# A change to a kernel

A Trainium2 kernel in Tile for eight cores. Each change is traced through the code before it is run; then its result is given, and at the end why.

## The inputs

From the reference program:

~~~python
kernel_name = 'mk_adaln_d1_jaxref_r4_eddf33'
~~~

The reference program's inputs, by name, type and shape, before any split over the cores:

~~~text
L0_attn_x: bfloat16 [16, 1024, 256]
L0_attn_q_w: bfloat16 [256, 256]
L0_attn_q_b: bfloat16 [256]
L0_attn_k_w: bfloat16 [256, 256]
L0_attn_k_b: bfloat16 [256]
L0_attn_v_w: bfloat16 [256, 256]
L0_attn_v_b: bfloat16 [256]
L0_attn_o_w: bfloat16 [256, 256]
L0_attn_o_b: bfloat16 [256]
L0_ffn_w_gate: bfloat16 [704, 256]
L0_ffn_w_up: bfloat16 [704, 256]
L0_ffn_w_down: bfloat16 [256, 704]
L0_c: bfloat16 [16, 256]
L0_wmod: bfloat16 [256, 1536]
~~~

## The kernel

This version passes the check below. Parts that the changes do not touch are left out, as marked.

~~~python
import numpy as np
import concourse.bass as bass
import concourse.tile as tile
from concourse import mybir
from contextlib import ExitStack
F32 = mybir.dt.float32
BF = mybir.dt.bfloat16
F16 = mybir.dt.float16
I32 = mybir.dt.int32
I16 = mybir.dt.int16
ACT = mybir.ActivationFunctionType
OP = mybir.AluOpType
X = mybir.AxisListType.X
D, H, HD, S, I = 256, 16, 16, 1024, 704
CR = 63
# ... lines 16 to 24 left out
def _consts(nc):
# ... lines 26 to 28 left out
    hi = ali.astype(np.float16)
    lo = (ali - hi.astype(np.float32)).astype(np.float16)
    kaug = np.zeros((2, 2, 16, 8, 512), np.float16)
    qaug = np.zeros((2, 16, 8, 512), np.float16)
    for h in range(H):
        for c in range(2):
            kaug[c, h % 2, 0, h // 2] = hi[h, 512 * c:512 * c + 512]
            kaug[c, h % 2, 1, h // 2] = lo[h, 512 * c:512 * c + 512]
# ... lines 37 to 41 left out
    B = -60000.0
    msk = np.stack([np.where(f > p, B, 0.0), np.where(f > p + 64, B, 0.0),
                    np.where(p > f, B, 0.0), np.where(p + 64 > f, B, 0.0)], 1)
    msk = np.concatenate([msk, msk], 0).astype(np.float16)
    i64 = np.concatenate([np.eye(64), np.eye(64)], 0).astype(np.float16)
    c = {}
    c["kaug"] = nc.inline_tensor(kaug, name="c_kaug")
    c["qaug"] = nc.inline_tensor(qaug, name="c_qaug")
    c["msk"] = nc.inline_tensor(msk, name="c_msk")
    c["i64"] = nc.inline_tensor(i64, name="c_i64")
    c["id32"] = nc.inline_tensor(np.eye(128, dtype=np.float32), name="c_id32")
    c["id16"] = nc.inline_tensor(np.eye(128, dtype=np.float16), name="c_id16")
    c["nid16"] = nc.inline_tensor((-np.eye(128)).astype(np.float16), name="c_nid16")
    return c
def kernel(tc, ins, outs):
    nc = tc.nc
    V, G, A, PE, SP = nc.vector, nc.gpsimd, nc.scalar, nc.tensor, nc.sync
    consts = _consts(nc)
    x_in, c_in = ins["L0_attn_x"], ins["L0_c"]
    out = outs[0]
    with ExitStack() as es:
# ... lines 63 to 72 stand in the diff
        cs = cp.tile([2, D], BF, name="cs")
        SP.dma_start(cs[:], c_in[:, :])
        xs = []
        for b in range(2):
            xt = cp.tile([128, 8, D], BF, name=f"xt{b}")
            xs.append(xt)
        def load_x(b, q):
            SP.dma_start(xs[b][:, 4 * q:4 * q + 4, :], x_in[b, 512 * q:512 * q + 512, :].rearrange("(t p) f -> p t f", p=128))
        load_x(0, 0)
        wm = cp.tile([128, 2, 6 * D], BF, name="wm")
        A.dma_start(wm[:], ins["L0_wmod"].rearrange("(k p) f -> p k f", p=128))
        id32 = cp.tile([128, 128], F32, name="id32")
        id16 = cp.tile([128, 128], F16, name="id16")
        nid16 = cp.tile([128, 128], F16, name="nid16")
        msk = cp.tile([128, 4, 128], F16, name="msk")
        i64 = cp.tile([128, 64], F16, name="i64")
        A.dma_start(id32[:], consts["id32"][:, :])
# ... lines 90 to 96 stand in the diff
        for i, nm in enumerate(("q", "k", "v")):
            SP.dma_start(bcol[:, i, :], ins[f"L0_attn_{nm}_b"].rearrange("(k p) -> p k", p=128))
        SP.dma_start(nid16[:], consts["nid16"][:, :])
        SP.dma_start(msk[:], consts["msk"][:, :, :])
        SP.dma_start(i64[:], consts["i64"][:, :])
        idb = cp.tile([128, 128], BF, name="idb")
        V.tensor_copy(idb[:], id16[:])
        zero = cp.tile([128, 136], F16, name="zero")
        V.memset(zero[:], 0.0)
        QA, KA, VA = {}, {}, {}
        def alloc_attn(b, c):
            qa = bp.tile([128, 8, 512], F16, name="QA", bufs=2)
            ka = bp.tile([128, 8, 512], F16, name="KA", bufs=3)
            va = bp.tile([128, 4, H, HD + 1], F16, name="VA", bufs=4)
            for j in range(2):
                SP.dma_start(qa[64 * j + 48:64 * j + 64, :, :], consts["qaug"][j, :, :, :])
                SP.dma_start(ka[64 * j + 48:64 * j + 64, :, :], consts["kaug"][c, j, :, :, :])
            G.memset(va[:, :, :, HD:HD + 1], 1.0)
            QA[b, c], KA[b, c], VA[b, c] = qa, ka, va
        ct = cp.tile([2, D], F32, name="ct")
        A.activation(ct[:], cs[:], ACT.Tanh, scale=0.5)
        V.scalar_tensor_tensor(ct[:], ct[:], 1.0, cs[:], op0=OP.add, op1=OP.mult)
        c2 = ct
        V.tensor_scalar(c2[:], ct[:], 128.0, None, op0=OP.mult)
        sT = cp.tile([128, 2, 2], F32, name="sT")
        p0 = ps([128, 2, 2])
        for k in range(2):
            PE.transpose(p0[:, k, :], c2[:, 128 * k:128 * k + 128], id32[0:2, 0:2])
        V.tensor_copy(sT[:], p0[:])
        sH = cp.tile([128, 2, 2], F16, name="sH")
        sL = cp.tile([128, 2, 2], F16, name="sL")
        V.tensor_copy(sH[:], sT[:])
        V.tensor_sub(sL[:], sT[:], sH[:])
        modT = cp.tile([128, 4, 2], F32, name="modT")
        for m in range(4):
            p0 = ps([128, 2])
            n = 0
            for k in range(2):
                for s_ in (sH, sL):
                    PE.matmul(p0[:], lhsT=wm[:, k, 128 * m:128 * m + 128], rhs=s_[:, k, :], start=n == 0, stop=n == 3)
                    n += 1
            V.tensor_scalar(modT[:, m, :], p0[:], 1.0 / 256, 1.0 if m >= 2 else 0.0, op0=OP.mult, op1=OP.add)
        ones = cp.tile([128, 128], F16, name="ones")
        V.memset(ones[:], 1.0)
        wT = {}
        def load_wT(nm):
            t = cp.tile([128, 2, D], BF, name=f"w{nm}T")
            p0 = ps([128, 2, D], BF)
            for k in range(2):
                for m in range(2):
                    PE.transpose(p0[:, k, 128 * m:128 * m + 128], wns[nm][:, m, 128 * k:128 * k + 128], idb[:])
            if nm == "q":
                A.activation(t[:], p0[:], ACT.Copy, scale=0.25)
            else:
                A.activation(t[:], p0[:], ACT.Copy)
# ... lines 152 to 154 left out
        bc32 = cp.tile([128, 3, 2], F32, name="bc32")
        V.tensor_copy(bc32[:], bcol[:])
        V.tensor_scalar(bc32[:, 0, :], bcol[:, 0, :], 0.25, None, op0=OP.mult)
        def ln_acc(mv, tiles, a, e):
            for i in range(a, e):
                st6 = wp.tile([128, 6], F32, name="st6", bufs=4)
                V.bn_stats(st6[:], tiles[i])
                V.bn_aggr(mv[:, i, :], st6[:])
        def ln_fin(mv, nt):
# ... lines 164 to 166 left out
            nb = wp.tile([128, 4], F32, name="lnb")
            V.tensor_scalar(v[:, :nt], mv[:, :nt, 1], 1e-5, None, op0=OP.add)
            V.tensor_scalar(y[:, :nt].bitcast(I32), v[:, :nt].bitcast(I32), 1, None, op0=OP.logical_shift_right)
            V.tensor_scalar(y[:, :nt].bitcast(I32), y[:, :nt].bitcast(I32), -1.0, float(0x5F3759DF), op0=OP.mult, op1=OP.add)
            for _ in range(3):
                V.tensor_tensor(a[:, :nt], y[:, :nt], y[:, :nt], op=OP.mult)
                V.scalar_tensor_tensor(a[:, :nt], a[:, :nt], -0.5, v[:, :nt], op0=OP.mult, op1=OP.mult)
                V.scalar_tensor_tensor(y[:, :nt], a[:, :nt], 1.5, y[:, :nt], op0=OP.add, op1=OP.mult)
            V.scalar_tensor_tensor(nb[:, :nt], mv[:, :nt, 0], -1.0, y[:, :nt], op0=OP.mult, op1=OP.mult)
            return y, nb
        qk_ready = set()
        used = [0, 0]
        def acq(k=0):
            while used[k] >= 2:
                yield
            used[k] += 1
        def rel(k=0):
            used[k] -= 1
        def qkv(b, hf):
            sc = nc.dram_tensor(f"sc{b}{hf}", [2, 2, 256, 512], F16)
            tl = [xs[b][:, 4 * hf + t, :] for t in range(4)]
            mv = wp.tile([128, 4, 2], F32, name="mv", bufs=4)
            ln_acc(mv, tl, 0, 2)
            yield
            ln_acc(mv, tl, 2, 4)
# ... lines 192 to 213 stand in the diff
            for nm, dst, i in (("k", KA[b, hf], 1), ("q", QA[b, hf], 0)):
                for m in range(2):
                    hi = wp.tile([128, 512], F16, name="hi", bufs=3)
                    lo = wp.tile([128, 512], F16, name="lo", bufs=3)
                    yield from acq()
                    p0 = ps([128, 512])
                    nn = 0
                    for s_ in (hH, hL):
                        for k in range(2):
                            PE.matmul(p0[:], lhsT=wT[nm][:, k, 128 * m:128 * m + 128], rhs=s_[:, k, :], start=nn == 0, stop=nn == 3)
                            nn += 1
# ... lines 225 to 238 stand in the diff
                p0 = ps([128, 2, D])
                for t in range(2):
                    for k in range(2):
                        o = 128 * (2 * t2 + t)
                        PE.matmul(p0[:, t, :], lhsT=hH[:, k, o:o + 128], rhs=wT["v"][:, k, :], start=k == 0, stop=k == 1)
                yield
                A.activation(VA[b, hf][:, 2 * t2:2 * t2 + 2, :, 0:HD], p0[:].rearrange("p t (h d) -> p t h d", d=HD), ACT.Copy)
                rel()
                yield
            qk_ready.add((b, hf))
        def max_ops(b, c, g):
            qa = QA[b, c]
            W = c + 1
            mx = wp.tile([128, 2, 4, W], F32, name=f"mx{c}", bufs=4)
            out_ = []
# ... lines 254 to 272 stand in the diff
                    V.tensor_copy(m16[:], mx[:].rearrange("p j t w -> p (j t w)"))
                else:
# ... lines 275 to 287 stand in the diff
            mx = wp.tile([128, 2, 2, 4, W], F32, name=f"mx{c}")
            for g2 in range(2):
                g = 2 * gg + g2
                for t in range(4):
                    for cc in range(W):
                        nk = 512 if cc < c else 128 * (t + 1)
                        for j in range(2):
                            o = 64 * j
                            p0 = xp.tile([128, 512], F32, name="xps")
                            last = cc == c
                            PE.matmul(p0[:, :nk], lhsT=qa[o:o + CR, g, 128 * t:128 * t + 128], rhs=KA[b, cc][o:o + CR, g, 0:nk],
                                      start=True, stop=not last, tile_position=(o, 0), skip_group_check=True)
                            if last:
                                for u in range(2):
                                    PE.matmul(p0[:, nk - 128 + 64 * u:nk - 64 + 64 * u], lhsT=msk[o:o + 64, 2 + u, :], rhs=i64[o:o + 64, :],
                                              start=False, stop=u == 1, tile_position=(o, 0), skip_group_check=True)
                            V.tensor_reduce(mx[:, j, g2, t, cc:cc + 1], p0[:, :nk], axis=X, op=OP.max)
            m16 = wp.tile([128, 16], F16, name="m16")
            if c == 0:
                V.tensor_copy(m16[:], mx[:].rearrange("p j g t w -> p (j g t w)"))
            else:
                V.tensor_tensor(m16[:].rearrange("p (j g t) -> p j g t", j=2, g=2), mx[:, :, :, :, 0], mx[:, :, :, :, 1], op=OP.max)
            pT = ps([16, 128])
            PE.matmul(pT[:], lhsT=m16[:], rhs=nid16[:], start=True, stop=True)
            mT = wp.tile([16, 128], F16, name="mT")
            V.tensor_copy(mT[:], pT[:])
            for j in range(2):
                SP.dma_start(qa[64 * j + CR:64 * j + CR + 1, 2 * gg:2 * gg + 2, :], mT[8 * j:8 * j + 8, :])
        Os, Ps, Abs = {}, {}, {}
        def qk_exp(b, c, g, kt):
            qa = QA[b, c]
            q0 = max(0, 128 * kt - 512 * c)
            n = 512 - q0
            ka = KA[b, kt // 4]
            kc = 128 * (kt % 4)
            sts = [stp.tile([128, 512], F32, name="sps") for j in range(2)]
            for j in range(2):
                o = 64 * j
                PE.matmul(sts[j][:, :n], lhsT=ka[o:o + 64, g, kc:kc + 128], rhs=qa[o:o + 64, g, q0:512],
                          start=True, stop=kt < 4 * c, tile_position=(o, 0), skip_group_check=True)
            if kt >= 4 * c:
                for u in range(2):
                    for j in range(2):
                        o = 64 * j
                        PE.matmul(sts[j][:, 64 * u:64 * u + 64], lhsT=msk[o:o + 64, u, :], rhs=i64[o:o + 64, :], start=False,
                                  stop=u == 1, tile_position=(o, 0), skip_group_check=True)
            pj = []
            for j in range(2):
                P = pp.tile([128, 512], BF, name="P")
                A.activation(P[:, :n], sts[j][:, :n], ACT.Exp)
                pj.append(P)
            Ps[b, c, g, kt] = pj
        def pv(b, c, g, kt):
            q0 = max(0, 128 * kt - 512 * c)
            if kt == 0:
                O = op.tile([128, 4, 2, HD + 1], F32, name="O")
                Os[b, c, g] = O
                PE.matmul(O[:].rearrange("p a b c -> p (a b c)"), lhsT=zero[:, 0:128], rhs=zero[:, 0:136], start=True, stop=False, skip_group_check=True)
            O = Os[b, c, g]
            pj = Ps.pop((b, c, g, kt))
            for j in range(2):
                for qt in range(q0 // 128, 4):
                    off = 128 * qt - q0
                    PE.matmul(O[:, qt, j, :], lhsT=pj[j][:, off:off + 128], rhs=VA[b, kt // 4][:, kt % 4, 2 * g + j, :],
                              start=False, stop=kt == 4 * c + qt, skip_group_check=True)
            if kt == 4 * c + 3:
                Ab = Abs[b, c]
                R = wp.tile([128, 4, 2], F32, name="R")
                V.reciprocal(R[:], O[:, :, :, HD])
                V.tensor_tensor(Ab[:, :, 32 * g:32 * g + 32].rearrange("p t (j d) -> p t j d", j=2), O[:, :, :, 0:HD],
# ... lines 358 to 396 stand in the diff
            yield
        NW = 2 * 88 * 2 + 6 * 32
        wall = cp.tile([128, 8, NW], F16, name="wall")
        def ffn_weights():
            wmine = cp.tile([128, NW], F16, name="wmine")
            G.memset(wmine[:], 0.0)
            for i, nm in enumerate(("gate", "up")):
                wn = wp.tile([88, D], BF, name="fwn")
                SP.dma_start(wn[:], ins[f"L0_ffn_w_{nm}"][:, :])
                wq = wp.tile([88, D], F16, name="fwq")
                yield from quant32(wn[:].rearrange("p (a e) -> p a e", e=16), wq[:].rearrange("p (a e) -> p a e", e=16), 88, 16)
                yield from acq()
                p0 = ps([128, 2, 88], F16)
                for k in range(2):
                    PE.transpose(p0[:, k, :], wq[:, 128 * k:128 * k + 128], id16[:88, :88])
                yield
                V.tensor_copy(wmine[:, 176 * i:176 * i + 176], p0[:].rearrange("p k n -> p (k n)"))
                rel()
                yield
# ... lines 416 to 422 stand in the diff
                P = 128 if k < 5 else 64
                PE.transpose(p0[:P, k, :], wq[:, 128 * k:128 * k + P], id16[:32, :32])
            yield
            V.tensor_copy(wmine[:, 352:352 + 160], p0[:, 0:5, :].rearrange("p k n -> p (k n)"))
            V.tensor_copy(wmine[:64, 512:544], p0[:64, 5, :])
            rel()
            yield
            stack = ExitStack()
            cc = stack.enter_context(tc.collective(replica_groups=[list(range(8))], shared_outs=[wall[:]], sems=1))
            (recv,) = cc.sems
            yield
            cc.remote_dma_broadcast_einops(wall[:], wmine[:], remote_sem=recv, repeat="R p f -> S p R f")
            for _ in range(12):
                yield
            cc.wait_inc(recv, 16, acquire=[wall[:]])
            stack.close()
            wall_ok[0] = True
            yield
        wall_ok = [False]
        def w_gu(i, k, q):
# ... lines 443 to 450 stand in the diff
            G.tensor_copy(sL32[:], sL[:])
            for k in range(2):
                for b in range(2):
                    G.tensor_scalar(sHB[:, k, b, :], ones[:], sH32[:, k, b:b + 1], None, op0=OP.mult)
                    G.tensor_scalar(sLB[:, k, b, :], ones[:], sL32[:, k, b:b + 1], None, op0=OP.mult)
            for b in range(2):
                for sec, nm in ((2, "ga"), (3, "sb"), (4, "cb"), (5, "gb")):
                    yield from acq()
                    p0 = ps([128, D])
                    n = 0
                    for k in range(2):
                        for s_ in (sHB, sLB):
                            PE.matmul(p0[:], lhsT=s_[:, k, b, :], rhs=wm[:, k, D * sec:D * sec + D], start=n == 0, stop=n == 3)
                            n += 1
                    yield
                    t = cp.tile([128, D], F32, name=f"{nm}{b}")
                    if nm == "sb":
                        A.activation(t[:], p0[:], ACT.Copy, scale=1.0 / 256)
# ... lines 469 to 476 stand in the diff
                        V.tensor_scalar(mg[:], mg[:], 0.25, None, op0=OP.max)
                        V.scalar_tensor_tensor(t[:], sg[:], -1.0, mg[:], op0=OP.add, op1=OP.mult)
                    rowmod[nm, b] = t
                    rel()
                    yield
            yield from acq()
            load_wT("o")
            rel()
            obr = cp.tile([1, D], BF, name="obr")
            SP.dma_start(obr[:], ins["L0_attn_o_b"][:].unsqueeze(0))
            one1 = cp.tile([1, 128], BF, name="one1")
            V.memset(one1[:], 1.0)
            bvB = cp.tile([128, 2, 128], BF, name="bvB")
            for k in range(2):
                G.tensor_scalar(bvB[:, k, :], ones[:], bc32[:, 2, k:k + 1], None, op0=OP.mult)
            yield from acq()
            pbo = ps([128, D])
            PE.matmul(pbo[:], lhsT=one1[:], rhs=obr[:], start=True, stop=False)
# ... lines 495 to 510 stand in the diff
                woG.append((hi, lo))
                yield
        def bcn(t, n):
            return t[:].unsqueeze(1).broadcast_to([128, n, D])
        def ffn(b, c, t0, n, pa=None, bk=0):
# ... lines 516 to 548 stand in the diff
            G.tensor_tensor(h2[:, :n], h2[:, :n], bcn(rowmod["sb", b], n), op=OP.add)
# ... lines 550 to 556 stand in the diff
            for t in range(n):
# ... lines 558 to 564 stand in the diff
            ym = bp.tile([128, 2, D], BF, name="ym", bufs=4)
            yms[b, c, t0] = ym
            hhs = {}
            def gu(t):
                hh = wp.tile([128, I], F16, name="hh", bufs=4)
                hhs[t] = hh
                for q in range(4):
                    yield from acq(bk)
                    pg = pa([128, 2, 176])
                    for i in range(2):
                        for k in range(2):
                            PE.matmul(pg[:, i, :].rearrange("p (r n) -> p r n", r=2), lhsT=xT[:, t, k, :], rhs=w_gu(i, k, q), start=k == 0, stop=k == 1)
                    yield
                    th = wp.tile([128, 176], F32, name="th")
                    A.activation(th[:], pg[:, 0, :], ACT.Tanh, scale=0.5)
                    V.scalar_tensor_tensor(th[:], th[:], 1.0, pg[:, 0, :], op0=OP.add, op1=OP.mult)
                    V.tensor_tensor(hh[:, 176 * q:176 * q + 176], th[:], pg[:, 1, :], op=OP.mult)
# ... lines 582 to 588 stand in the diff
                for k in range(6):
# ... lines 590 to 598 stand in the diff
                p0 = pa([128, D])
                for k in range(6):
# ... lines 601 to 609 stand in the diff
                yield from rest(0)
            else:
                a, e = gu(1), rest(0)
                while a or e:
                    if a and next(a, 1):
                        a = None
                    if e and next(e, 1):
                        e = None
                    yield
                yield from rest(1)
            ready.append((b, c, t0, n))
        yms, ready = {}, []
        def gathers():
            while True:
                if not ready:
                    yield
                    continue
                b, c, t0, ns = ready.pop(0)
                ym = yms[b, c, t0]
                every = nc.dram_tensor(f"ev{b}{c}{t0}", [8, 128, ns * D], BF)
                stack = ExitStack()
                cc = stack.enter_context(tc.collective(replica_groups=[list(range(8))], shared_outs=[every[:, :, :]], sems=1))
                (recv,) = cc.sems
                yield
                cc.remote_dma_broadcast_einops(every[:, :, :], ym[:, :ns, :].rearrange("p t f -> p (t f)"), remote_sem=recv, repeat="R p f -> S R p f")
                for _ in range(10 if not tail[0] else 0):
                    yield
                cc.wait_inc(recv, 16, acquire=[every[:, :, :]])
                stack.close()
                r0 = 512 * c + 128 * t0
                for r in range(8):
                    SP.dma_start(out[2 * r + b, r0:r0 + 128 * ns, :].rearrange("(t p) f -> p t f", p=128), every[r, :, :].rearrange("p (t f) -> p t f", f=D))
                yield
        tail = [False]
        def run(*gens):
            for g_ in gens:
                yield from g_
        def waitfor(cond):
            while not cond():
                yield
        def lazy(f, *a):
            yield from f(*a)
        steps = [(b, c, g, kt) for b in range(2) for c in range(2) for g in range(8) for kt in range(4 * c + 4)]
        first = {}
        for i, (b, c, g, kt) in enumerate(steps):
            if kt == 0:
                first[b, c, g] = i
        LAT = 5
        load_x(0, 1)
        for _ in qkv(0, 0):
            pass
        load_x(1, 0)
# ... lines 662 to 728 stand in the diff
~~~

## The check

Each version is built for the chip and then run in the instruction-level simulator with its race detector on. The run must end, and the outputs must be finite and agree with the reference within bounds. A version can fail by a data race, a semaphore race, a deadlock, NaN or inf, wrong values, a read of memory that it has not written, or a refusal by the build. The simulator fills memory that was never written with NaN and refuses most reads of bytes that still belong to an earlier tile. Tile gives a tile its slot at its first write; tiles of one tag take their slots in the order in which the code first writes them, while other ready work may be reordered; a deadlock over slots is found when the kernel is built.

## Change 1, to the kernel above

~~~diff
--- before.py
+++ after.py
@@ -63,10 +63,10 @@
         cp = es.enter_context(tc.sbuf_pool(name="const", bufs=1))
         bp = es.enter_context(tc.sbuf_pool(name="batch", bufs=2))
         wp = es.enter_context(tc.sbuf_pool(name="work", bufs=2))
-        pp = es.enter_context(tc.sbuf_pool(name="pexp", bufs=10))
+        pp = es.enter_context(tc.sbuf_pool(name="pexp", bufs=6))
         stp = es.enter_context(tc.psum_pool(name="st", bufs=3))
         op = es.enter_context(tc.psum_pool(name="acc", bufs=1))
-        xp = es.enter_context(tc.psum_pool(name="mxp", bufs=2))
+        xp = es.enter_context(tc.psum_pool(name="mxp", bufs=1))
         mp = es.enter_context(tc.psum_pool(name="misc", bufs=2))
         def ps(shape, dt=F32):
             return mp.tile(shape, dt, name="mps", tag="mps")
@@ -90,7 +90,7 @@
         SP.dma_start(id16[:], consts["id16"][:, :])
         wns = {}
         for nm in ("k", "q", "v", "o"):
-            wn = wp.tile([128, 2, D], BF, name="wn", bufs=3)
+            wn = wp.tile([128, 2, D], BF, name="wn", bufs=2)
             (A if nm in "qk" else SP).dma_start(wn[:], ins[f"L0_attn_{nm}_w"].rearrange("(k p) f -> p k f", p=128))
             wns[nm] = wn
         bcol = cp.tile([128, 3, 2], BF, name="bcol")
@@ -192,22 +192,22 @@
             yield
             r, nb = ln_fin(mv, 4)
             hH = bp.tile([128, 2, 512], F16, name="hH")
-            hL = bp.tile([128, 2, 512], F16, name="hL")
-            n = wp.tile([128, 4, D], F32, name="h2", bufs=1)
+            hL = bp.tile([128, 2, 512], F16, name="hL", bufs=1)
+            nh = [wp.tile([128, 2, D], F32, name="hx", bufs=4) for _ in range(2)]
             for t in range(4):
-                G.tensor_scalar(n[:, t, :], tl[t], r[:, t:t + 1], nb[:, t:t + 1], op0=OP.mult, op1=OP.add)
+                G.tensor_scalar(nh[t // 2][:, t % 2, :], tl[t], r[:, t:t + 1], nb[:, t:t + 1], op0=OP.mult, op1=OP.add)
             yield
             yield
             for k in range(2):
                 yield from acq()
                 p0 = ps([128, 512])
                 for t in range(4):
-                    PE.transpose(p0[:, 128 * t:128 * t + 128], n[:, t, 128 * k:128 * k + 128], id32[:])
+                    PE.transpose(p0[:, 128 * t:128 * t + 128], nh[t // 2][:, t % 2, 128 * k:128 * k + 128], id32[:])
                 yield
                 h32 = wp.tile([128, 512], F32, name="h32")
+                A.activation(hH[:, k, :], p0[:], ACT.Identity, bias=modT[:, k, b:b + 1], scale=modT[:, 2 + k, b:b + 1])
                 A.activation(h32[:], p0[:], ACT.Identity, bias=modT[:, k, b:b + 1], scale=modT[:, 2 + k, b:b + 1])
                 rel()
-                V.tensor_copy(hH[:, k, :], h32[:])
                 G.tensor_sub(hL[:, k, :], h32[:], hH[:, k, :])
                 yield
             alloc_attn(b, hf)
@@ -225,14 +225,19 @@
                     yield
                     bias = bc32[:, i, m:m + 1]
                     A.activation(hi[:], p0[:], ACT.Identity, bias=bias)
-                    V.scalar_tensor_tensor(lo[:], p0[:], bias, hi[:], op0=OP.add, op1=OP.subtract)
+                    if (b, hf) == (0, 0):
+                        V.scalar_tensor_tensor(lo[:], p0[:], bias, hi[:], op0=OP.add, op1=OP.subtract)
+                    else:
+                        f32 = wp.tile([128, 512], F32, name="h32")
+                        A.activation(f32[:], p0[:], ACT.Identity, bias=bias)
+                        G.tensor_sub(lo[:], f32[:], hi[:])
                     rel()
                     SP.dma_start(sc[i, 0, 128 * m:128 * m + 128, :], hi[:])
                     SP.dma_start(sc[i, 1, 128 * m:128 * m + 128, :], lo[:])
                     yield
                 for s_, w in enumerate((0, 1, 0) if nm == "k" else (0, 0, 1)):
                     for j in range(2):
-                        SP.dma_start(dst[64 * j + 16 * s_:64 * j + 16 * s_ + 16, :, :],
+                        (A if (b, hf) == (0, 0) and j else SP).dma_start(dst[64 * j + 16 * s_:64 * j + 16 * s_ + 16, :, :],
                                      sc[i, w, :, :].rearrange("(g j d) c -> j d g c", j=2, d=16)[j])
             for t2 in range(2):
                 yield from acq()
@@ -254,19 +259,18 @@
             def op(t, cc):
                 nk = 512 if cc < c else 128 * (t + 1)
                 last = cc == c
-                pj = [xp.tile([128, 512], F32, name="xps") for j in range(2)]
+                px = xp.tile([128, 2, 512], F32, name="xps")
                 for j in range(2):
                     o = 64 * j
-                    PE.matmul(pj[j][:, :nk], lhsT=qa[o:o + CR, g, 128 * t:128 * t + 128], rhs=KA[b, cc][o:o + CR, g, 0:nk],
+                    PE.matmul(px[:, j, :nk], lhsT=qa[o:o + CR, g, 128 * t:128 * t + 128], rhs=KA[b, cc][o:o + CR, g, 0:nk],
                               start=True, stop=not last, tile_position=(o, 0), skip_group_check=True)
                 if last:
                     for u in range(2):
                         for j in range(2):
                             o = 64 * j
-                            PE.matmul(pj[j][:, nk - 128 + 64 * u:nk - 64 + 64 * u], lhsT=msk[o:o + 64, 2 + u, :], rhs=i64[o:o + 64, :],
+                            PE.matmul(px[:, j, nk - 128 + 64 * u:nk - 64 + 64 * u], lhsT=msk[o:o + 64, 2 + u, :], rhs=i64[o:o + 64, :],
                                       start=False, stop=u == 1, tile_position=(o, 0), skip_group_check=True)
-                for j in range(2):
-                    V.tensor_reduce(mx[:, j, t, cc:cc + 1], pj[j][:, :nk], axis=X, op=OP.max)
+                V.tensor_reduce(mx[:, :, t, cc], px[:, :, :nk], axis=X, op=OP.max)
             def fin0():
                 m16 = wp.tile([128, 8], F16, name="m16")
                 if W == 1:
@@ -275,13 +279,15 @@
                     V.tensor_tensor(m16[:].rearrange("p (j t) -> p j t", j=2), mx[:, :, :, 0], mx[:, :, :, 1], op=OP.max)
                 return m16
             def fin1(m16):
-                pT = xp.tile([8, 128], F32, name="xps")
+                pT = ps([8, 128])
                 PE.matmul(pT[:], lhsT=m16[:], rhs=nid16[:], start=True, stop=True)
+                return pT
+            def fin2(pT):
                 mT = wp.tile([8, 128], F16, name="mT")
                 V.tensor_copy(mT[:], pT[:])
                 for j in range(2):
                     SP.dma_start(qa[64 * j + CR:64 * j + CR + 1, g, :], mT[4 * j:4 * j + 4, :])
-            return [(op, t, cc) for t in range(4) for cc in range(W)], fin0, fin1
+            return [(op, t, cc) for t in range(4) for cc in range(W)], fin0, fin1, fin2
         def stage_max(b, c, gg):
             qa = QA[b, c]
             W = c + 1
@@ -358,39 +364,47 @@
                                 R[:].unsqueeze(3).broadcast_to([128, 4, 2, HD]), op=OP.mult)
         C22 = float(2 ** 22)
         def quant32(src, dst, P, nb):
-            mx = wp.tile([128, 44], F32, name="qmx", bufs=3)
-            rs = wp.tile([128, 44], F32, name="qrs", bufs=3)
+            mx = wp.tile([128, 32], F32, name="qmx", bufs=4)
+            rs = wp.tile([128, 32], F32, name="qrs", bufs=4)
             V.tensor_reduce(mx[:P, :nb], src, axis=X, op=OP.max, apply_absolute_value=True)
-            V.tensor_scalar(mx[:P, :nb], mx[:P, :nb], 1.0 / 6.0, 1e-12, op0=OP.mult, op1=OP.max)
+            yield
+            V.tensor_scalar(mx[:P, :nb], mx[:P, :nb], (1.0 + 2.0 ** -22) / 6.0, 1e-12, op0=OP.mult, op1=OP.max)
+            yield
             V.reciprocal(rs[:P, :nb], mx[:P, :nb])
-            V.tensor_scalar(rs[:P, :nb], rs[:P, :nb], 1.0 - 2.0 ** -22, None, op0=OP.mult)
-            y = wp.tile([128, 44, 16], F32, name="qy")
-            m = wp.tile([128, 44, 16], F32, name="qm")
-            q = wp.tile([128, 44, 16], F16, name="qq")
+            y = wp.tile([128, 32, 16], F32, name="qy", bufs=4)
+            m = wp.tile([128, 32, 16], F32, name="qm", bufs=4)
+            q = y
             G.tensor_tensor(y[:P, :nb], src, rs[:P, :nb].unsqueeze(2).broadcast_to([P, nb, 16]), op=OP.mult)
             yield
             yield
             V.tensor_scalar(m[:P, :nb].bitcast(I32), y[:P, :nb].bitcast(I32), 0x7F800000, None, op0=OP.bitwise_and)
+            yield
             V.tensor_scalar(m[:P, :nb], m[:P, :nb], 1.0, 1.5 * C22, op0=OP.max, op1=OP.mult)
-            V.tensor_tensor(y[:P, :nb], y[:P, :nb], m[:P, :nb], op=OP.add)
-            V.tensor_tensor(q[:P, :nb], y[:P, :nb], m[:P, :nb], op=OP.subtract)
+            G.tensor_tensor(y[:P, :nb], y[:P, :nb], m[:P, :nb], op=OP.add)
+            G.tensor_tensor(q[:P, :nb], y[:P, :nb], m[:P, :nb], op=OP.subtract)
             G.tensor_tensor(dst, q[:P, :nb], mx[:P, :nb].unsqueeze(2).broadcast_to([P, nb, 16]), op=OP.mult)
             yield
             yield
+            yield
         def quant16(src, dst, nb):
-            mx = wp.tile([128, 44], F32, name="hmx", bufs=3)
-            rs = wp.tile([128, 44], F32, name="hrs", bufs=3)
+            mx = wp.tile([128, 44], F32, name="hmx", bufs=4)
+            rs = wp.tile([128, 44], F32, name="hrs", bufs=4)
             V.tensor_reduce(mx[:, :nb], src, axis=X, op=OP.max, apply_absolute_value=True)
+            yield
             V.tensor_scalar(mx[:, :nb], mx[:, :nb], 1.0 / 6.0, 1e-12, op0=OP.mult, op1=OP.max)
+            yield
             V.reciprocal(rs[:, :nb], mx[:, :nb])
-            y = wp.tile([128, 44, 16], F16, name="hy", bufs=3)
-            m = wp.tile([128, 44, 16], F16, name="hm")
+            y = wp.tile([128, 44, 16], F16, name="hy", bufs=4)
+            m = wp.tile([128, 44, 16], F16, name="hm", bufs=4)
             G.tensor_tensor(y[:, :nb], src, rs[:, :nb].unsqueeze(2).broadcast_to([128, nb, 16]), op=OP.mult)
             yield
             yield
             V.tensor_scalar(m[:, :nb].bitcast(I16), y[:, :nb].bitcast(I16), 0x7C00, None, op0=OP.bitwise_and)
+            yield
             V.tensor_scalar(m[:, :nb], m[:, :nb], 1.0, 768.0, op0=OP.max, op1=OP.mult)
+            yield
             V.tensor_tensor(y[:, :nb], y[:, :nb], m[:, :nb], op=OP.add)
+            yield
             V.tensor_tensor(y[:, :nb], y[:, :nb], m[:, :nb], op=OP.subtract)
             G.tensor_tensor(dst, y[:, :nb], mx[:, :nb].unsqueeze(2).broadcast_to([128, nb, 16]), op=OP.mult)
             yield
@@ -416,7 +430,9 @@
             wn = wp.tile([32, I], BF, name="fwn2", bufs=1)
             SP.dma_start(wn[:], ins["L0_ffn_w_down"][:, :])
             wq = wp.tile([32, I], F16, name="fwq2", bufs=1)
-            yield from quant32(wn[:].rearrange("p (a e) -> p a e", e=16), wq[:].rearrange("p (a e) -> p a e", e=16), 32, 44)
+            for u in range(2):
+                sl = slice(352 * u, 352 * u + 352)
+                yield from quant32(wn[:, sl].rearrange("p (a e) -> p a e", e=16), wq[:, sl].rearrange("p (a e) -> p a e", e=16), 32, 22)
             yield from acq()
             p0 = ps([128, 6, 32], F16)
             for k in range(6):
@@ -443,8 +459,8 @@
             return wall[:, 2 * q:2 * q + 2, 176 * i + 88 * k:176 * i + 88 * k + 88]
         rowmod, woG, boG = {}, [], []
         def rowmods():
-            sHB = cp.tile([128, 2, 2, 128], F16, name="sHB")
-            sLB = cp.tile([128, 2, 2, 128], F16, name="sLB")
+            sHB = wp.tile([128, 2, 2, 128], F16, name="xq", bufs=4)
+            sLB = wp.tile([128, 2, 2, 128], F16, name="xq", bufs=4)
             sH32 = cp.tile([128, 2, 2], F32, name="sH32")
             sL32 = cp.tile([128, 2, 2], F32, name="sL32")
             G.tensor_copy(sH32[:], sH[:])
@@ -469,8 +485,8 @@
                     elif nm == "cb":
                         A.activation(t[:], p0[:], ACT.Copy, scale=1.0 / 256, bias=1.0)
                     else:
-                        sg = wp.tile([128, D], F32, name="sg", bufs=1)
-                        mg = wp.tile([128, D], F32, name="mg", bufs=1)
+                        sg = wp.tile([128, D], F32, name="y0", bufs=3)
+                        mg = wp.tile([128, D], F32, name="y0", bufs=3)
                         A.activation(t[:], p0[:], ACT.Copy, scale=1.0 / 256)
                         V.tensor_scalar(sg[:], t[:], 0.0, 2.0, op0=OP.is_ge, op1=OP.mult)
                         V.scalar_tensor_tensor(mg[:], t[:], -1.0, t[:], op0=OP.mult, op1=OP.max)
@@ -495,16 +511,23 @@
             for k in range(2):
                 PE.matmul(pbo[:], lhsT=bvB[:, k, :], rhs=wT["o"][:, k, :], start=False, stop=k == 1)
             for b in range(2):
-                t = cp.tile([128, D], F32, name=f"boG{b}")
+                t = wp.tile([128, D], F32, name="y0", bufs=3)
                 V.tensor_tensor(t[:], pbo[:], rowmod["ga", b][:], op=OP.mult)
-                boG.append(t)
+                bh = cp.tile([1, D], F16, name=f"boH{b}")
+                bl = cp.tile([1, D], F16, name=f"boL{b}")
+                V.tensor_copy(bh[:], t[0:1, :])
+                V.tensor_sub(bl[:], t[0:1, :], bh[:])
+                hl = cp.tile([2, D], F16, name=f"boG{b}")
+                SP.dma_start(hl[0:1, :], bh[:])
+                SP.dma_start(hl[1:2, :], bl[:])
+                boG.append(hl)
             rel()
             yield
             for b in range(2):
                 hi = cp.tile([128, 2, D], F16, name=f"woH{b}")
                 lo = cp.tile([128, 2, D], F16, name=f"woL{b}")
                 for k in range(2):
-                    w32 = wp.tile([128, D], F32, name="w32", bufs=1)
+                    w32 = wp.tile([128, D], F32, name="y0", bufs=3)
                     G.tensor_tensor(w32[:], wT["o"][:, k, :], rowmod["ga", b][:], op=OP.mult)
                     V.tensor_copy(hi[:, k, :], w32[:])
                     G.tensor_sub(lo[:, k, :], w32[:], hi[:, k, :])
@@ -516,33 +539,35 @@
             pa = pa or ps
             Ab = Abs[b, c]
             x1 = bp.tile([128, 2, D], F32, name="x1", bufs=4)
-            G.tensor_tensor(x1[:, :n, :], xs[b][:, 4 * c + t0:4 * c + t0 + n, :], bcn(boG[b], n), op=OP.add)
             yield from acq(bk)
             pT = pa([128, 2, 2, 128], F16)
             for t in range(n):
                 for k in range(2):
                     PE.transpose(pT[:, t, k, :], Ab[:, t0 + t, 128 * k:128 * k + 128], id16[:])
             yield
-            aT = bp.tile([128, 2, 2, 128], F16, name="aT")
+            aT = bp.tile([128, 2, 2, 128], F16, name="aT", bufs=3)
             A.activation(aT[:, :n], pT[:, :n], ACT.Copy)
             rel(bk)
             yield
             yield from acq(bk)
             p0 = pa([128, 2, D])
             for t in range(n):
+                PE.matmul(p0[:, t, :], lhsT=idb[:], rhs=xs[b][:, 4 * c + t0 + t, :], start=True, stop=False)
+                PE.matmul(p0[:, t, :], lhsT=ones[0:2, :], rhs=boG[b][:], start=False, stop=False)
                 i = 0
                 for k in range(2):
                     for w in woG[b]:
-                        PE.matmul(p0[:, t, :], lhsT=aT[:, t, k, :], rhs=w[:, k, :], start=i == 0, stop=i == 3)
+                        PE.matmul(p0[:, t, :], lhsT=aT[:, t, k, :], rhs=w[:, k, :], start=False, stop=i == 3)
                         i += 1
             yield
-            V.tensor_tensor(x1[:, :n, :], p0[:, :n, :], x1[:, :n, :], op=OP.add)
+            A.activation(x1[:, :n, :], p0[:, :n, :], ACT.Copy)
             rel(bk)
+            yield
             mv = wp.tile([128, 4, 2], F32, name="mv", bufs=4)
             ln_acc(mv, [x1[:, t, :] for t in range(n)], 0, n)
             yield
             r, nb = ln_fin(mv, n)
-            h2 = wp.tile([128, 2, D], F32, name="hx", bufs=3)
+            h2 = wp.tile([128, 2, D], F32, name="hx", bufs=4)
             for t in range(n):
                 G.tensor_scalar(h2[:, t, :], x1[:, t, :], r[:, t:t + 1], nb[:, t:t + 1], op0=OP.mult, op1=OP.add)
             G.tensor_tensor(h2[:, :n], h2[:, :n], bcn(rowmod["cb", b], n), op=OP.mult)
@@ -550,7 +575,7 @@
             yield
             yield
             yield
-            xq = wp.tile([128, 2, D], F16, name="xq")
+            xq = wp.tile([128, 2, D], F16, name="xq", bufs=4)
             yield from quant32(h2[:, :n].rearrange("p t (a e) -> p (t a) e", e=16), xq[:, :n].rearrange("p t (a e) -> p (t a) e", e=16), 128, 16 * n)
             yield from acq(bk)
             pT = pa([128, 2, 2, 128], F16)
@@ -558,7 +583,7 @@
                 for k in range(2):
                     PE.transpose(pT[:, t, k, :], xq[:, t, 128 * k:128 * k + 128], id16[:])
             yield
-            xT = bp.tile([128, 2, 2, 128], F16, name="xT")
+            xT = bp.tile([128, 2, 2, 128], F16, name="xT", bufs=4)
             A.activation(xT[:, :n], pT[:, :n], ACT.Copy)
             rel(bk)
             yield
@@ -582,7 +607,7 @@
                     rel(bk)
                     yield
             def rest(t):
-                hq = wp.tile([128, I], F16, name="hq")
+                hq = hhs[t]
                 yield from quant16(hhs[t][:].rearrange("p (a e) -> p a e", e=16), hq[:].rearrange("p (a e) -> p a e", e=16), 44)
                 yield from acq(bk)
                 pT2 = pa([128, 6, 128], F16)
@@ -590,9 +615,9 @@
                     P = 128 if k < 5 else 64
                     PE.transpose(pT2[:P, k, :], hq[:, 128 * k:128 * k + P], id16[:])
                 yield
-                hT = wp.tile([128, 6, 128], F16, name="hT")
+                hT = wp.tile([128, 6, 128], F16, name="hT", bufs=4)
                 A.activation(hT[:, 0:5, :], pT2[:, 0:5, :], ACT.Copy)
-                V.tensor_copy(hT[:64, 5, :], pT2[:64, 5, :])
+                A.activation(hT[:64, 5, :], pT2[:64, 5, :], ACT.Copy)
                 rel(bk)
                 yield
                 yield from acq(bk)
@@ -601,9 +626,10 @@
                     P = 128 if k < 5 else 64
                     PE.matmul(p0[:].rearrange("p (r n) -> p r n", r=8), lhsT=hT[:P, k, :], rhs=wall[:P, :, 352 + 32 * k:384 + 32 * k], start=k == 0, stop=k == 5)
                 yield
-                y0 = wp.tile([128, D], F32, name="y0")
-                V.scalar_tensor_tensor(y0[:], p0[:], 0.5, rowmod["gb", b][:], op0=OP.mult, op1=OP.mult)
+                y0 = wp.tile([128, D], F32, name="y0", bufs=3)
+                A.activation(y0[:], p0[:], ACT.Copy, scale=0.5)
                 rel(bk)
+                G.tensor_tensor(y0[:], y0[:], rowmod["gb", b][:], op=OP.mult)
                 G.tensor_tensor(ym[:, t, :], y0[:], x1[:, t, :], op=OP.add)
             yield from gu(0)
             if n == 1:
@@ -662,67 +688,84 @@
         load_x(1, 1)
         done_chunks = set()
         att = lambda b, c: (lambda: (b, c) in done_chunks)
-        streams = [
-            run(qkv(0, 1), waitfor(lambda: len(woG) == 2 and wall_ok[0]), waitfor(att(0, 0)), lazy(ffn, 0, 0, 0, 2), waitfor(att(0, 1)), lazy(qkv, 1, 1),
-                lazy(ffn, 0, 1, 0, 2), waitfor(att(1, 0)), lazy(ffn, 1, 0, 0, 2)),
-            run(rowmods(), ffn_weights(), waitfor(att(0, 0)), lazy(qkv, 1, 0), lazy(ffn, 0, 0, 2, 2), waitfor(att(0, 1)),
-                lazy(ffn, 0, 1, 2, 2), waitfor(att(1, 0)), lazy(ffn, 1, 0, 2, 2)),
-            gathers(),
-        ]
         maxq = []
         groups = [(b, c, g) for b in range(2) for c in range(2) for g in range(8)]
         gi = [0]
-        pend1 = []
+        pend1, pend2 = [], []
         def pull_group():
             b, c, g = groups[gi[0]]
             gi[0] += 1
-            ops, fin0, fin1 = max_ops(b, c, g)
+            ops, fin0, fin1, fin2 = max_ops(b, c, g)
             ln, S0 = 4 * c + 4, first[b, c, g]
             for k, o in enumerate(ops):
-                maxq.append([S0 - LAT - ln + (k + 1) * ln / len(ops), o, (fin0, fin1) if k == len(ops) - 1 else None])
+                maxq.append([S0 - LAT - ln + (k + 1) * ln / len(ops), o, (fin0, fin1, fin2) if k == len(ops) - 1 else None])
+        def max_fin():
+            while pend2:
+                f, pT = pend2.pop(0)
+                f(pT)
+                rel()
+            if pend1 and used[0] < 2:
+                f1, f2, m16 = pend1.pop(0)
+                used[0] += 1
+                pend2.append((f2, f1(m16)))
         def do_max(i):
-            while pend1:
-                f, m16 = pend1.pop(0)
-                f(m16)
-            while True:
-                if not maxq:
-                    if gi[0] == len(groups) or groups[gi[0]][:2] not in QA or groups[gi[0]][:2] not in qk_ready:
-                        return
-                    pull_group()
-                if maxq[0][0] > i:
-                    return
-                _, (f, t, cc), fin = maxq.pop(0)
-                f(t, cc)
-                if fin:
-                    pend1.append((fin[1], fin[0]()))
+            if not maxq:
+                if gi[0] == len(groups) or groups[gi[0]][:2] not in qk_ready:
+                    return False
+                pull_group()
+            if maxq[0][0] > i:
+                return False
+            _, (f, t, cc), fin = maxq.pop(0)
+            f(t, cc)
+            if fin:
+                pend1.append((fin[1], fin[2], fin[0]()))
+            return True
+        pro = run(rowmods(), ffn_weights(), qkv(0, 1))
+        k = 0
+        while do_max(-1):
+            max_fin()
+            for _ in range(4):
+                next(pro, None)
+        for _ in range(4):
+            max_fin()
+        for _ in pro:
+            pass
+        streams = [
+            run(waitfor(att(0, 0)), lazy(qkv, 1, 0), lazy(ffn, 0, 0, 0, 2), waitfor(att(0, 1)), lazy(qkv, 1, 1),
+                lazy(ffn, 0, 1, 0, 2), waitfor(att(1, 0)), lazy(ffn, 1, 0, 0, 2)),
+            run(waitfor(att(0, 0)), lazy(ffn, 0, 0, 2, 2), waitfor(att(0, 1)),
+                lazy(ffn, 0, 1, 2, 2), waitfor(att(1, 0)), lazy(ffn, 1, 0, 2, 2)),
+        ]
+        gat = gathers()
         with tc.manual_schedule(engines={mybir.EngineType.PE, mybir.EngineType.Activation, mybir.EngineType.DVE, mybir.EngineType.Pool}):
-            do_max(-1)
-            do_max(-1)
             prev = None
             for i, st_ in enumerate(steps):
                 b, c, g, kt = st_
                 if g == 0 and kt == 0:
                     Abs[b, c] = bp.tile([128, 4, D], F16, name="Ab")
+                sa, sb_ = streams if i % 2 else streams[::-1]
                 qk_exp(*st_)
+                next(sa, None)
                 do_max(i)
+                next(sb_, None)
+                max_fin()
                 if prev:
                     pv(*prev)
                     if prev[2:] == (7, 4 * prev[1] + 3):
                         done_chunks.add(prev[:2])
                 prev = st_
-                for g_ in streams if i % 2 else (streams[1], streams[0], streams[2]):
-                    next(g_, None)
+                next(sa, None)
+                do_max(i)
+                next(sb_, None)
+                next(gat)
             pv(*prev)
             done_chunks.add((1, 1))
             tail[0] = True
-            def pax(shape, dt=F32):
-                return xp.tile(shape, dt, name="xps")
-            ts = [ffn(1, 1, 0, 2), ffn(1, 1, 2, 2, pax, 1)]
-            live = streams[:2] + ts
-            for k in range(400):
+            live = streams + [ffn(1, 1, 0, 1), ffn(1, 1, 1, 1), ffn(1, 1, 2, 1), ffn(1, 1, 3, 1)]
+            for k in range(600):
                 live = [g_ for g_ in live if next(g_, 1) is None]
-                next(streams[2])
+                next(gat)
                 if not live and not ready:
                     break
             for k in range(3):
-                next(streams[2])
+                next(gat)
~~~

### Trace

1. The hunks in order.
- Pools: `pexp` 10→6, `mxp` 2→1.
- `wn` bufs 3→2.
- `qkv`: `hL` 2→1; `n` becomes two `hx` tiles; `hH` is written by ACT from PSUM.
- `lo`: ACT+Pool route under tag `h32`, except for (0,0); some (0,0) DMAs move to the ACT queue.
- `max_ops`: one two-bank tile `px`, one reduce; `fin1` uses `ps`, new `fin2`.
- `quant32`/`quant16`: more yields, 4 buffers; in `quant32` also `q = y`, 32 blocks at most, sums moved to Pool.
- Down weights are quantised in two halves.
- `rowmods`: tags `xq` and `y0` reused; `boG` becomes [2, D] F16.
- `ffn`: x and bias enter by matmul; buffer counts for `aT`, `hx`, `xq`, `xT`, `hT`, `y0`; `hq = hhs[t]`.
- Driver: prologue `pro`, two streams, `max_fin`, four one-tile `ffn` calls in the tail.

2. PSUM: `st` 3, `acc` 1, `misc` 2, and `px` of 2×512×4 = 4096 bytes, 2 banks, one buffer. Total 8 banks. `px[:, 0]` and `px[:, 1]` are whole banks, so the row tiles at partitions 0 and 64 write different banks, and each `start=True` clears only its own. The reduce reads [128, 2, nk] across two banks, which the Trainium skill's advanced-details page allows in one instruction. Its output `mx[:, :, t, cc]` is [128, 2]. Every byte of `:nk` was written by the score matmul. Closed.

3. SBUF per partition, in bytes. Less: pexp 4096, wn 1024, hL 2048, h2 4096, qq 2816, sHB/sLB 2048, sg/mg 2048, old boG 2048, w32 1024, hq 2816, qmx/qrs 32; sum 24096. More: hx 2048, qy 2560, qm 2560, hmx/hrs 352, hy 1408, hm 2816, xq 2048, y0 1024, boH/boL/boG 3072, aT 1024, xT 2048, hT 3072; sum 24032. Net −64, so the change does not enlarge the footprint; padding moves only a few small tags.

4. `wn` with two slots: k and q fill them, v waits for the first release, o for the second. The k and q transposes need `idb`, from `id16`, whose DMA is issued before the v and o loads on SP. The calls of `load_wT` for k, q, v are left out; the o call is in `rowmods`. Nothing printed closes a cycle.

5. `qkv`: `nh[t // 2][:, t % 2, ...]` covers t = 0..3 and the transposes read the same indices. `hx` needs two slots here plus one for the other stream's `ffn`, within 4. `hL` has one buffer, and the calls of `qkv` are sequential. For `lo`, Pool reads `f32` and `hi`, both SBUF; ACT reads `p0` before `rel()`. Legal.

6. `quant32`: largest counts are 16·2 = 32, 16 and 22; 2·352 = 704 = I. `q = y` is F32, subtracted in place element for element; the magic-number add and subtract remain separate fp32 instructions. The factor (1+2^-22)/6 makes its reciprocal smaller, replacing the removed multiply; the extra scale of 2^-22 in `mx` is negligible. `quant16` in place on `hh`: `src` is read by the maximum and by the first multiply, and `dst` is written only at the end.

7. `ffn` accumulation: for each t, x by identity with start, then `ones[0:2]` against `boG` (K = 2, high plus low row), then four products, the last with stop. Does start for t=1 spoil t=0 in the same bank? Group t=0 has already ended and only bits are cleared, not data. `boG` rows are filled by two DMAs from `bh` and `bl` at partition 0. The sum equals the old x + boG + product.

8. Prologue. Group 0 has times −8..−5, group 1 −4..−1, group 2 starts at 0; so `do_max(-1)` succeeds eight times. `max_fin` takes a `misc` credit only when `used[0] < 2` and returns it one call later; the four extra calls drain both groups. `pro` yields while holding at most one credit. The weight collective closes before any gather, and `wall` is acquired before `ffn` reads it.

9. Readiness during the loop: `qkv` takes about 20 calls, a two-tile `ffn` about 51, and each stream gets two calls per step. In (0,1), 128 calls: stream one needs about 71. In (1,0), 64 calls: `qkv(1,1)` ends near call 20, about step 107, and its first maximum is due at step 116. In (1,1), 128 calls finish the rest. So `QA` exists in time and the tail begins with both streams finished.

10. Could `max_fin` starve so that `qk_exp` reads the row before its DMA? The last operation is due at S0−5, leaving tries at S0−5 to S0−2 for `fin1`, with `fin2` by S0−1. Starvation needs both streams to hold a credit at four successive `max_fin` calls. A stream that had to wait in `waitfor` resumes in the second slot of a step, after `done_chunks.add`, and its next holds are mostly on even calls (`qkv` 4, 6, ...; `ffn` 0, 2, 16, 18, ...), thus mostly after `max_fin` has run. A blocked `acq` can shift parity, but the two streams are offset by about 20 calls (about 10 in the last chunk), so their dense stretches overlap little. Not strictly excluded, unlikely.

11. Tail, four one-tile `ffn` under manual order. x1, hx, mv, qmx, qrs, qy, qm, xq, xT, hh, hmx, hrs, hy, hm, hT and ym each have 4 slots and each call has one live. `y0` (3) is written and read within one segment. `aT` has 3. Round 0: calls 1 and 2 transpose. Round 1: they copy to `aT` and release; 3 and 4 transpose. Round 2: 1 and 2 are blocked; 3 and 4 copy, and call 4 wants a fourth `aT`. Round 3: call 1's matmuls read the first `aT`.

12. Is that a cycle? Call 4's copy waits on ACT for call 1's matmuls on PE. Those need a `misc` slot: call 3's `pT` is released by call 3's copy, which is earlier on ACT. Their other operands are ready, and no PE instruction before them waits for call 4's copy. Call 2's matmuls come after call 1's and then get call 4's slot. The wait reaches forward in code order, but across engines it resolves.

13. `pexp` 6: two tiles per step, four live before `pv` of the previous step. `px` single: the reduce follows its matmuls at once, so the next write waits only on earlier DVE work. Gathers: names `ev110` to `ev113` are distinct, and output rows 512 + 128·t0 with one tile each do not overlap.

14. The riskiest new access is the fourth `aT`, closed by `rel(bk)` after call 3's copy, which frees the bank for call 1's matmuls. The next risk is a late `fin1` credit. No fault was found to be certain; the forecast is a pass.

Verdict before the run: it passes the check (chance of passing: 75 in 100).

### Result

The version passed the check.

## Why change 1 passed

A near version deadlocked:

~~~text
concourse.bass_interp.DeadlockException: Deadlock detected!
Tile hT_7772 (needed by I-7773, InstActivation from kernel.py::619) is waiting for a slot of tag 'hT' (without tag= or offset=, a tile's tag is its name) of pool 'work' (bufs=2); all of that tag's slots are held by hT_7752, hT_7755.
Tile mps_7778 (needed by I-7779, InstMatmult from kernel.py::627) is waiting for a slot of tag 'mps' (without tag= or offset=, a tile's tag is its name) of pool 'misc' (bufs=2); all of that tag's slots are held by mps_7758, mps_7765.
If the tiles on a line above must be live at the same time, raise bufs= for their tag or give some of them another tag.
[cut]
~~~

From that version to this one:

~~~diff
--- before.py
+++ after.py
@@ -460,6 +460,6 @@
         rowmod, woG, boG = {}, [], []
         def rowmods():
-            sHB = cp.tile([128, 2, 2, 128], F16, name="sHB")
-            sLB = cp.tile([128, 2, 2, 128], F16, name="sLB")
+            sHB = wp.tile([128, 2, 2, 128], F16, name="xq", bufs=4)
+            sLB = wp.tile([128, 2, 2, 128], F16, name="xq", bufs=4)
             sH32 = cp.tile([128, 2, 2], F32, name="sH32")
             sL32 = cp.tile([128, 2, 2], F32, name="sL32")
@@ -616,5 +616,5 @@
                     PE.transpose(pT2[:P, k, :], hq[:, 128 * k:128 * k + P], id16[:])
                 yield
-                hT = wp.tile([128, 6, 128], F16, name="hT")
+                hT = wp.tile([128, 6, 128], F16, name="hT", bufs=4)
                 A.activation(hT[:, 0:5, :], pT2[:, 0:5, :], ACT.Copy)
                 A.activation(hT[:64, 5, :], pT2[:64, 5, :], ACT.Copy)
~~~

The riskiest place is the tail, where four one-tile `ffn` calls share the two `misc` banks inside `tc.manual_schedule`. In `rest`, each call puts `pT2` in a bank, copies it to `hT` and runs `rel(bk)`. Only after a second `acq(bk)` do its matmuls read `hT`.

When the calls move together, calls 1 and 2 fill two `hT` tiles and give back their credits. Calls 3 and 4 then take both banks for `pT2` before call 1 gets `p0`.

With two slots this is a cycle, and the ids fit it. `hT_7752` and `hT_7755` are likely calls 1 and 2; `mps_7758` and `mps_7765` are the `pT2` of calls 3 and 4. Call 3's copy into `hT_7772` needs a slot that call 1's matmuls release. Those matmuls need `mps_7778`, and neither bank is freed before that copy runs, since call 4's copy comes after it on ACT and needs an `hT` slot too.

`hT = wp.tile([128, 6, 128], F16, name="hT", bufs=4)` gives each call a slot, so the copies run and free both banks. The deciding rule comes from the message: a tile waits while all slots of its tag are held.

The kernel before the change stood with two slots because its tail added only two `ffn` calls, the second on `xp` with its own credit.

`aT` keeps three slots against the same pattern: call 3's copy frees a bank for call 1.

On a chip. No chip run of this version is shown, and a pass in the simulator leaves that open.

The trace in hindsight. The forecast was right. Step 11 decided it by giving `hT` four slots for four calls, but it did not draw the cycle that two slots make. Step 12 drew that cycle for `aT` and closed it correctly: two `aT` slots would be too few, three are enough.

One clause is too narrow: step 10 says that starvation needs both streams to hold a credit, but a two-tile `ffn` interleaves `gu(1)` with `rest(0)`, so one stream can hold both credits if `gu(1)` falls behind. The byte sums in step 3 (24096 less, 24032 more) recount correctly.

Step 4 rested on left-out calls of `load_wT`. Step 10 rested on estimated call parity. The result settles both doubts for this schedule in the check, without proving the parity argument.

To carry over. When more generators are interleaved over the same few PSUM banks in a manual schedule, check each SBUF tag that is filled before its reader acquires a bank: at least one copy must have a slot while the other calls hold all the banks.
